# A change to a kernel

A Trainium2 kernel in raw Bass. Each change is traced through the code before it is run; then its result is given, and at the end why.

## The inputs

From the reference program:

~~~python
kernel_name = 'mk_audio_tower_d2_tok_audfeat1024_r4_10583d'
~~~

The reference program's inputs, by name, type and shape:

~~~text
x: float32 [64, 64, 256]
L0_tok_W1: float32 [1024, 256]
L0_tok_b1: float32 [256]
L0_tok_W2: float32 [256, 256]
L0_tok_b2: float32 [256]
L0_attn_w_q: float32 [256, 256]
L0_attn_w_k: float32 [256, 256]
L0_attn_w_v: float32 [256, 256]
L0_attn_w_o: float32 [256, 256]
L0_ffn_w_gate: float32 [256, 8]
L0_ffn_w_expert: float32 [256, 256]
L0_ffn_b_expert: float32 [256]
L1_attn_phazor_real: float32 [256]
L1_attn_phazor_imag: float32 [256]
L1_attn_phazor_init_real: float32 [256]
L1_attn_phazor_init_imag: float32 [256]
L1_attn_last_conv_real: float32 [256]
L1_attn_last_conv_imag: float32 [256]
L1_ffn_Wg: float32 [256, 8]
L1_ffn_W1: float32 [8, 256, 512]
L1_ffn_W2: float32 [8, 256, 512]
L1_ffn_W3: float32 [8, 512, 256]
~~~

## The kernel

This version passes the check below. Parts that the changes do not touch are left out, as marked.

~~~python
from contextlib import ExitStack
import concourse.bass as bass
from concourse import mybir
F32 = mybir.dt.float32
BF16 = mybir.dt.bfloat16
I32 = mybir.dt.int32
ALU = mybir.AluOpType
ACT = mybir.ActivationFunctionType
AX = mybir.AxisListType.X
def audio_tower_kernel(
    nc, x, W1, b1, W2, b2, w_q, w_k, w_v, w_o, w_gate, w_expert, b_expert,
    ph_re, ph_im, pi_re, pi_im, lc_re, lc_im, Wg, M1, M2, M3, out,
):
    P = 128
    B, V, T_IN = x.shape
    DM = W1.shape[1]
    CH = DM // P
    STRIDE = 8
    L = T_IN // STRIDE
    NTOK = B * L
    TILES = NTOK // P
    TS = 4
    STEPS = TILES // TS
    SB = B // STEPS
    SN = TS * P
    BT = P // L
    NH = 16
    HD = DM // NH
    DBLK = DM // 32
    VW = HD + 1
# ... lines 31 to 36 left out
    MAGIC = 12582912.0
    SLOTS = (2 * NTOK + E * (P - 1)) // P
    EARLY = 2 * TS
    FIRST = TILES - TS
    FULL_EARLY, FULL = ((2 * n * P - E * (P - 1) + P - 1) // P for n in (EARLY, FIRST))
# ... lines 42 to 46 left out
    assert L == 32 and BT == TS and HD == 16 and STEPS == 4 and SLOTS % 2 == 1 and FULL % 2 == 1
    xs = nc.dram_tensor("mixture_rows_in", [NTOK, DM], F32, kind="Internal").ap()
# ... lines 49 to 52 left out
    with ExitStack() as ctx:
        def sb(name, shape, dt=F32):
            return ctx.enter_context(nc.sbuf_tensor(name, shape, dt))
        def sem(name):
            return ctx.enter_context(nc.semaphore(name))
# ... lines 58 to 79 left out
        b1c = sb("b1c", [P, CH])
# ... lines 81 to 87 left out
        wm = sb("wm", [P, 4])
        wmi = sb("wmi", [P, 4])
        wsum = sb("wsum", [P, 4])
        H = sb("H", [P, TILES, DM])
# ... lines 92 to 110 left out
        X4 = [part(m, 0, TS * DM).rearrange("p (t d) -> p t d", t=TS) for m in (Eb, PT, x1, vtok)]
        VX_W = BT * TS * NH * VW
        W1s = part(M1s, VX_W, STRIDE * DM).rearrange("p (r d) -> p r d", r=STRIDE)
        h1T = part(M1s, VX_W + STRIDE * DM, CH * SN).rearrange("p (c n) -> p c n", c=CH)
        xin = part(M3s, 0, 2 * SB * T_IN).rearrange("p (u b t) -> p u b t", u=2, b=SB)
# ... lines 116 to 121 stand in the diff
        wter = PT[:].rearrange("p a h k -> p (a h k)").bitcast(BF16).rearrange("p (w c n) -> p w c n", w=4, c=CH)
        uR = [part(ktok, u * CH * SN, CH * SN) for u in range(2)]
        uI = part(qtok, 0, CH * SN)
        ra = part(N3, 0, 8 * TILES * E).rearrange("p (s t e) -> p s t e", s=8, t=TILES)
        biases = part(N3, 0, 2 * DM).rearrange("p (a d) -> p a d", a=2)
# ... lines 127 to 155 left out
        def stats(n):
            return {k: sb(f"{k}_{n}", s) for k, s in dict(
# ... lines 158 to 165 left out
        sv = sb("sv", [P, 20, CH])
        CT = sb("CT", [P, CH, L + 1])
        ST = sb("ST", [P, CH, L + 1])
        Wr = sb("Wr", [P, CH, L])
        Wi = sb("Wi", [P, CH, L])
        tmpT = sb("tmpT", [P, 4, CH, L])
# ... lines 172 to 191 left out
        bank = [psum[:, i, :] for i in range(8)]
        def banks(i):
            return psum[:, i:i + 2, :].rearrange("p a b -> p (a b)")
        d_w1, d_x0, d_x1, d_w2, d_b, d_att = (
            sem(n) for n in "d_w1 d_x0 d_x1 d_w2 d_b d_att".split())
        d_we, d_vec, d_moe, d_m3, d_vp = (
            sem(n) for n in "d_we d_vec d_moe d_m3 d_vp".split())
        d_xs = [sem(f"d_xs{i}") for i in range(STEPS)]
        d_copied, d_fetch0, d_fetch1, d_deliver, d_zero = (
            sem(n) for n in "d_copied d_fetch0 d_fetch1 d_deliver d_zero".split())
        d_acc = [sem(f"d_acc{i}") for i in range(STEPS)]
        v_gate_table, v_gate_slot, p_gate_table = (
            sem(n) for n in "v_gate_table v_gate_slot p_gate_table".split())
        g_const, g_pow, g_input_im, g_turned, v_state_re, v_state_im = (
            sem(n) for n in "g_const g_pow g_input_im g_turned v_state_re v_state_im".split())
        g_decay = sem("g_decay")
        v_tile, v_dst, v_ssm_added = (sem(n) for n in "v_tile v_dst v_ssm_added".split())
        v_chain, v_ask, v_batch_in, v_xq_rows, v_batch_att, v_oq_rows = (
            sem(n) for n in "v_chain v_ask v_batch_in v_xq_rows v_batch_att v_oq_rows".split())
        v_att_added, v_norm2, v_scales, v_qk, v_less_max, v_probsT = (
            sem(n) for n in "v_att_added v_norm2 v_scales v_qk v_less_max v_probsT".split())
        v_att_rows, v_abs_sum, v_ternary, v_ssm_out, v_mask = (
            sem(n) for n in "v_att_rows v_abs_sum v_ternary v_ssm_out v_mask".split())
        v_mask2, v_slot_expert, v_exp, v_gated, v_gate_in = (
            sem(n) for n in "v_mask2 v_slot_expert v_exp v_gated v_gate_in".split())
        v_logit_gap, v_norm3_in, v_norm4_in, v_columns_read, v_hot, v_row, v_src = (
            sem(n) for n in "v_logit_gap v_norm3_in v_norm4_in v_columns_read v_hot v_row v_src".split())
        v_kept, v_ffn_added, v_ranked, v_scan_in = (sem(n) for n in "v_kept v_ffn_added v_ranked v_scan_in".split())
        v_norm1_in, v_att_scale, a_norm1, a_att_quant, a_in_quant, a_norm2 = (
            sem(n) for n in "v_norm1_in v_att_scale a_norm1 a_att_quant a_in_quant a_norm2".split())
        p_abs_sum, p_ternaryT, p_layer1, p_layer2, p_batch_in, p_xqT = (
            sem(n) for n in "p_abs_sum p_ternaryT p_layer1 p_layer2 p_batch_in p_xqT".split())
        p_qkv, p_scores, p_values, p_batch_att, p_oqT, p_proj = (
            sem(n) for n in "p_qkv p_scores p_values p_batch_att p_oqT p_proj".split())
        p_norm2T, p_expert, p_places, p_places2, p_norm3T, p_ssm_rows = (
            sem(n) for n in "p_norm2T p_expert p_places p_places2 p_norm3T p_ssm_rows".split())
        p_norm4T, p_logits, p_slotT, p_up_h, p_up_g, p_actT = (
            sem(n) for n in "p_norm4T p_logits p_slotT p_up_h p_up_g p_actT".split())
        p_down, p_table = (
            sem(n) for n in "p_down p_table".split())
        a_norm3, a_norm4, a_ternaryT, a_pad, a_hidden, a_xqT = (
            sem(n) for n in "a_norm3 a_norm4 a_ternaryT a_pad a_hidden a_xqT".split())
        a_qkv, a_exp, a_oqT, a_norm2T, a_norm3T, a_norm4T = (
            sem(n) for n in "a_qkv a_exp a_oqT a_norm2T a_norm3T a_norm4T".split())
        a_pair_gate, a_gate, a_decay, a_slotT, a_silu, a_actT = (
# ... lines 237 to 244 stand in the diff
                eng.wait_ge(s, n)
        def done(slot, lag):
            return max(0, min(STEPS, slot - lag + 1))
        def together_of(i):
# ... lines 249 to 253 left out
        LAGS = range(6)
        A_LAG, B_LAG, C_LAG, D_LAG, N_LAG, S_LAG = LAGS
        SLOTS_OF_STEPS = STEPS + C_LAG
        @block.sync
# ... lines 258 to 271 stand in the diff
            sp.dma_start(W2s[:], W2.rearrange("(c p) d -> p c d", p=P)).then_inc(d_w2, 16)
            load_x(1)
            sp.dma_start(WE[:, :, 0:DM], w_expert.rearrange("(c p) d -> p c d", p=P)).then_inc(d_we, 16)
# ... lines 275 to 283 stand in the diff
            for i in range(STEPS):
                sp.wait_ge(a_qkv, TS * (i + 1))
                if i > 0:
                    sp.wait_ge(p_values, BT * i)
                for b in range(BT):
                    for t in range(TS):
                        sp.dma_start(Vx[32 * t:32 * t + 32, b, t].rearrange("k h n -> k (h n)"),
# ... lines 291 to 297 stand in the diff
                    sp.dma_start(M2s[:], M2.rearrange("e (c p) h -> p e c h", p=P)).then_inc(d_moe, 16)
            sp.wait_ge(p_values, BT * STEPS)
            sp.wait_ge(p_layer2, TS * STEPS)
            sp.dma_start(M1s[:], M1.rearrange("e (c p) h -> p e c h", p=P)).then_inc(d_moe, 16)
            for i in range(STEPS):
                sp.wait_ge(a_norm4, TS * (i + 1))
                sp.dma_start(xs_tiles[:, TS * i:TS * (i + 1), :], X4[i]).then_inc(d_xs[i], 16)
                sp.wait_ge(v_ssm_added, i + 1)
                sp.dma_start(acc_tiles[:, TS * i:TS * (i + 1), :], H[:, TS * i:TS * (i + 1), :]).then_inc(d_acc[i], 16)
            sp.wait_ge(d_deliver, 16 * MIXED)
            sp.dma_start(out_rows.rearrange("(p r) d -> p (r d)", p=P),
                         acc[0:NTOK, :].rearrange("(p r) d -> p (r d)", p=P)).then_inc(d_copied, 16)
            sp.wait_ge(d_copied, 16)
            sp.wait_ge(d_deliver, 16 * SLOTS)
        @block.gpsimd
        def _(pool):
            gp = nc.gpsimd
            gp.iota(row_no[:], pattern=[[1, P]], base=0, channel_multiplier=0,
                    allow_small_or_imprecise_dtypes=True).then_inc(g_const, 1)
            for t, v in ((ident_b, 0.0), (ident, 0.0), (tri_b, 1.0), (batch_mean, 1.0 / L), (ones_e, 1.0),
                         (ones, 1.0), (ones_b, 1.0), (mhalf, -0.5), (mask2, 0.0), (zeros, 0.0)):
                gp.memset(t if t is zeros else t[:], v).then_inc(g_const, 1)
            gp.iota(rank_w[:], pattern=[[-1, E]], base=E, channel_multiplier=0,
                    allow_small_or_imprecise_dtypes=True).then_inc(g_const, 1)
            gp.iota(slot_no[:], pattern=[[1, SLOTS]], base=0, channel_multiplier=0,
                    allow_small_or_imprecise_dtypes=True).then_inc(g_const, 1)
            pool.wait_ge(g_const, 13)
            for t in (ident_b, ident):
                gp.affine_select(out=t[:], in_=t[:], compare_op=ALU.not_equal, fill=1.0, base=0,
                                 pattern=[[-1, P]], channel_multiplier=1).then_inc(g_const, 1)
            gp.affine_select(out=tri_b[:], in_=tri_b[:], compare_op=ALU.is_ge, fill=0.0, base=0,
                             pattern=[[1, P]], channel_multiplier=-1).then_inc(g_const, 1)
            bm = batch_mean[:].rearrange("p (a b) -> p a b", b=L)
            gp.affine_select(out=bm, in_=bm, compare_op=ALU.is_ge, fill=0.0, base=0,
                             pattern=[[-L, BT], [0, L]], channel_multiplier=1).then_inc(g_const, 1)
            pool.wait_ge(g_const, 17)
            gp.affine_select(out=bm, in_=bm, compare_op=ALU.is_ge, fill=0.0, base=L - 1,
                             pattern=[[L, BT], [0, L]], channel_multiplier=-1).then_inc(g_const, 1)
            gp.memset(vtok[:], 1.0).then_inc(g_const, 1)
            gp.memset(Vx, 0.0).then_inc(g_const, 1)
            gp.iota(row_p[:], pattern=[[0, 1]], base=0, channel_multiplier=1,
                    allow_small_or_imprecise_dtypes=True).then_inc(g_const, 1)
            gp.iota(tile_no[:], pattern=[[0, 2], [P, TILES]], base=P, channel_multiplier=0,
                    allow_small_or_imprecise_dtypes=True).then_inc(g_const, 1)
            gp.iota(unread[:], pattern=[[-NTOK, 2]], base=NTOK + P, channel_multiplier=1,
                    allow_small_or_imprecise_dtypes=True).then_inc(g_const, 1)
            gp.iota(expert_no[:], pattern=[[1, E]], base=0, channel_multiplier=0,
                    allow_small_or_imprecise_dtypes=True).then_inc(g_const, 1)
# ... lines 346 to 350 left out
            power(sv[:, 3, :], sv[:, 2, :])
            def cbl(u):
                return u.rearrange("p (c b l) -> p c b l", c=CH, l=L)
            def table(a):
                return a.rearrange("p c (a l) -> p c a l", a=1).to_broadcast([P, CH, SB, L])
# ... lines 356 to 359 left out
            def turn_re(i):
                uRs = uR[i % 2]
                pool.wait_ge(v_state_re, i + 1)
                gp.tensor_tensor(cbl(uRs), cbl(uRs), table(CT[:, :, 0:L]), ALU.mult).then_inc(g_turned, 1)
            def turn_im(i):
                pool.wait_ge(v_state_im, i + 1)
                gp.tensor_tensor(cbl(uI), cbl(uI), table(ST[:, :, 0:L]), ALU.mult).then_inc(g_turned, 1)
            for slot in range(SLOTS_OF_STEPS):
                iA, iB, iC, iD, iN, iS = (step_of(slot, lag) for lag in LAGS)
                if iA == 0:
                    pool.wait_ge(a_decay, 1)
                    gp.memset(RT, 0.0).then_inc(g_decay, 1)
                    pool.wait_ge(g_decay, 1)
                    rt = RT.rearrange("p (c b l) -> p c b l", c=CH, l=L)
                    for c in range(CH):
                        gp.tensor_scalar(rt[:, c, :, 1:L], rt[:, c, :, 1:L], sv[:, 4, c:c + 1], None, ALU.add
# ... lines 376 to 409 left out
            def fetch(j):
# ... lines 411 to 421 left out
                rows = xs[0:(EARLY if j < FULL_EARLY else FIRST) * P, :] if j < FULL else xs
                gp.indirect_dma_start(xrow[:, j % 2, :], None, rows,
                                      bass.IndirectOffsetOnAxis(ap=src_i[:, j:j + 1], axis=0)
                                      ).then_inc((d_fetch0, d_fetch1)[j % 2], 16)
            def deliver(j):
# ... lines 427 to 433 left out
                elif j < FULL:
                    to = acc[0:FIRST * P, :]
                elif j < MIXED:
# ... lines 437 to 460 left out
                    rstd_norm4(3)
                if j > 0:
                    deliver(j - 1)
            deliver(SLOTS - 1)
# ... lines 465 to 494 stand in the diff
                    a.activation(Eb[:, b % 2], Eb[:, b % 2], ACT.Exp).then_inc(a_exp, 1)
            def gate_exp(i):
                act.wait_ge(v_gate_in, i + 1)
                a.activation(r0[:, 3], r0[:, 2], ACT.Exp).then_inc(a_gate, 1)
            def norm(S, i, rows, ready, signal):
                act.wait_ge(ready, i + 1)
                for t in range(TS):
                    a.activation(rows[:, t, :], H[:, TS * i + t, :], ACT.Identity, bias=S["am"][:, t:t + 1],
                                 scale=S["rstd"][:, t:t + 1]).then_inc(signal, 1)
            def att_columns(i):
                act.wait_ge(p_oqT, i + 1)
                wait(act, p_proj, TS * i)
                a.activation(oqT[:].rearrange("p c n -> p (c n)"), bank[3].bitcast(BF16), ACT.Copy).then_inc(a_oqT, 1)
            def att_quant(i):
                act.wait_ge(v_att_scale, i + 1)
                for t in range(TS):
                    r = a.activation(O[i % 2][:, t, :], O[i % 2][:, t, :], ACT.Copy, bias=MAGIC,
                                     scale=SD["s"][:, t:t + 1])
                r.then_inc(a_att_quant, 1)
            def norm2_rows(i):
                act.wait_ge(v_norm2, i + 1)
                for t in range(TS):
                    a.activation(O[i % 2][:, t, :], H[:, TS * i + t, :], ACT.Identity, bias=SD["am"][:, t:t + 1],
                                 scale=SD["rstd"][:, t:t + 1]).then_inc(a_norm2, 1)
            def norm2_columns(i):
                act.wait_ge(p_norm2T, i + 1)
                a.activation(xT.rearrange("p c n -> p (c n)"), banks(0), ACT.Copy).then_inc(a_norm2T, 1)
            def expert_rows(i, tiles=range(TS)):
                wait(act, v_ffn_added, i)
                for t in tiles:
                    act.wait_ge(p_expert, TS * i + t + 1)
                    a.activation(EO[:, t, :], bank[6 + t % 2][:, 0:DE], ACT.Copy).then_inc(a_expert, 1)
            def keys_masked(i):
                act.wait_ge(v_qk, i + 1)
                kT = ktok[:, 1, :].rearrange("p (t n k) -> p t n k", t=TS, n=DBLK)
                for h in range(2):
                    r = a.activation(KT[:, :, :, 32 * h:32 * (h + 1)], kT, ACT.Copy, scale=head_mask[:, h:h + 1])
                r.then_inc(a_k_masked, 1)
# ... lines 533 to 550 stand in the diff
                    gate_exp(iN)
                if together:
                    act.wait_ge(v_norm1_in, together_of(iB))
                    wait(act, p_expert, TS * done(slot - 1, D_LAG))
                    wait(act, v_xq_rows, iB)
                    for t in range(TS):
                        r = a.activation(x1[:, t, :], H[:, TS * iB + t, :], ACT.Identity, bias=nm1[:, t:t + 1],
                                         scale=SB1["rstd"][:, t:t + 1])
                    r.then_inc(a_norm1, 1)
                    att_quant(iD)
                elif iD is not None:
                    att_quant(iD)
                if iN is not None and (iN <= 1):
                    gate_exp(iN)
                if iC is not None and (together or iA is None):
                    exps(iC, range(0, 2))
                if together:
                    act.wait_ge(v_scales, iB + 1)
# ... lines 569 to 582 stand in the diff
                                     ).then_inc(a_ternaryT, 1)
                if iD is not None:
                    att_columns(iD)
                if iB is not None:
                    act.wait_ge(p_xqT, iB + 1)
                    wait(act, p_qkv, TS * iB)
                    a.activation(xqT[:].rearrange("p c n -> p (c n)"), bank[4].bitcast(BF16), ACT.Copy).then_inc(a_xqT, 1)
                if iA is not None and iA > 0:
                    hidden(1)
                if iC is not None and iN is None:
                    exps(iC, range(2, BT))
                if iA is not None and iC is not None:
                    embed(iA)
                if iB is not None:
# ... lines 597 to 599 left out
                    if iB == 0:
                        act.wait_ge(g_const, 19)
                    for t in range(TS):
                        act.wait_ge(p_qkv, TS * iB + t + 1)
                        qk = bank[(3, 5)[t % 2]]
                        a.activation(qtok[:, t, :], qk[:, 0:DM], ACT.Copy, scale=SB1["sw"][:, 0, t:t + 1])
                        a.activation(ktok[:, 0, DM * t:DM * (t + 1)], qk[:, DM:2 * DM], ACT.Copy,
                                     scale=SB1["sw"][:, 1, t:t + 1])
                        a.activation(vtok[:, t, :, 0:HD],
                                     bank[(2, 4)[t % 2]][:, 0:DM].rearrange("p (h d) -> p h d", d=HD),
                                     ACT.Copy, scale=SB1["sw"][:, 2, t:t + 1]).then_inc(a_qkv, 1)
                if iA is not None and iA > 0 and iC is None:
                    embed(iA)
                if iC is not None and iN is not None:
                    exps(iC, range(2, BT))
                if iN is not None:
# ... lines 616 to 620 left out
                    a.activation(xT3, banks(0), ACT.Copy).then_inc(a_norm3T, 1)
# ... lines 622 to 634 left out
            def norm4_columns(i):
                act.wait_ge(p_norm4T, i + 1)
                wait(act, p_logits, i)
                a.activation(x4T[i].rearrange("p c n -> p (c n)"), banks(0), ACT.Copy).then_inc(a_norm4T, 1)
            def table_rows(n):
                act.wait_ge(v_hot, n + 1)
                a.activation(tables[n][:, :, :, 1, :], in_slot[n], ACT.Copy, scale=row_p[:, 0:1]).then_inc(a_part, 1)
            def gap_exp(n, ts):
                act.wait_ge(v_logit_gap, n)
                a.activation(rs[:, 4, ts], rs[:, 3, ts], ACT.Exp).then_inc(a_pair_gate, 1)
# ... lines 645 to 662 left out
            a.activation(xT3, banks(4), ACT.Copy).then_inc(a_norm3T, 1)
# ... lines 664 to 668 left out
            def last_norm3_columns():
                act.wait_ge(p_norm3T, STEPS)
                act.wait_ge(v_columns_read, 1)
                for c in range(CH):
                    r = a.activation(xT3[:, SN * c:SN * (c + 1)], bank[(1, 7)[c]], ACT.Copy)
# ... lines 674 to 677 left out
            def late_norm4_columns(i):
                act.wait_ge(p_norm4T, i + 1)
                act.wait_ge(p_logits, i)
                for c in range(CH):
                    r = a.activation(x4T[i][:, c, :], bank[(1, 7)[c]], ACT.Copy)
                r.then_inc(a_norm4T, 1)
            def slot_rows(j, u):
                act.wait_ge(p_slotT, j + 1)
                a.activation(xrT[:, u].rearrange("p c n -> p (c n)"), bank[0][:, 0:DM], ACT.Copy).then_inc(a_slotT, 1)
# ... lines 687 to 689 left out
            def slot_act(j, u):
                act.wait_ge(p_actT, j + 1)
                a.activation(actT[:, u].rearrange("p c n -> p (c n)"), bank[4 + u], ACT.Copy).then_inc(a_actT, 1)
            def slot_out(j):
# ... lines 694 to 701 left out
                a.activation(yrow[:, j % 4, :], bank[6][:, 0:DM], ACT.Copy, scale=gate_slot[:, j:j + 1]
# ... lines 703 to 737 left out
        def _(dve):
            v = nc.vector
            chain = [0]
            def ln(ins):
                chain[0] += 1
                ins.then_inc(v_chain, 1)
                return chain[0]
            def own(n=None):
                dve.wait_ge(v_chain, chain[0] if n is None else n)
            asked = [0]
            def ask(ins):
                asked[0] += 1
# ... lines 750 to 768 stand in the diff
            ln(v.tensor_tensor(bias_rest, biases, hi, ALU.subtract))
            own()
            ln(v.tensor_copy(mid, bias_rest))
            ln(v.tensor_scalar(bias3[:], hi, ident[:, 0:1], None, ALU.mult))
            own()
            ln(v.tensor_tensor(bias_rest, bias_rest, mid, ALU.subtract))
# ... lines 775 to 780 stand in the diff
            ln(v.tensor_tensor(t[5], pr, pr, ALU.mult))
            ln(v.tensor_tensor(t[6], pim, pim, ALU.mult))
            ln(v.tensor_scalar(t[7], pr, -1.0, None, ALU.mult))
            ln(v.tensor_scalar(t[8], pim, -1.0, None, ALU.mult))
            own()
# ... lines 786 to 792 stand in the diff
            own()
            ln(v.tensor_tensor(t[9], t[9], t[10], ALU.add))
            own()
            ln(v.reciprocal(t[11], t[9]))
# ... lines 797 to 799 left out
            own()
            ln(v.tensor_tensor(t[12], t[12], t[10], ALU.add))
            own()
            ln(v.tensor_tensor(t[14], t[12], t[12], ALU.mult))
# ... lines 804 to 821 stand in the diff
                ln(v.memset(CT[:, :, 0:1], 1.0))
                ln(v.memset(ST[:, :, 0:1], 0.0))
                ln(v.tensor_tensor(CT[:, :, 1:2], one(t[12]), one(t[3]), ALU.mult))
                ln(v.tensor_tensor(ST[:, :, 1:2], one(t[13]), one(t[3]), ALU.mult))
                own()
                n = 1
                while n < L:
                    cn = CT[:, :, n:n + 1].to_broadcast([P, CH, n])
                    sn = ST[:, :, n:n + 1].to_broadcast([P, CH, n])
# ... lines 831 to 841 left out
                bc = lambda k: one(vec[:, k, :]).to_broadcast([P, CH, L])
                ln(v.tensor_tensor(q[0], CT[:, :, 0:L], bc(2), ALU.mult))
                ln(v.tensor_tensor(q[1], ST[:, :, 0:L], bc(3), ALU.mult))
                ln(v.tensor_tensor(q[2], CT[:, :, 0:L], bc(3), ALU.mult))
                ln(v.tensor_tensor(q[3], ST[:, :, 0:L], bc(2), ALU.mult))
# ... lines 847 to 859 left out
                dve.wait_ge(a_decay, 1)
                ln(v.tensor_tensor(t[18], t[14], t[4], ALU.mult))
                ln(v.scalar_tensor_tensor(t[19], t[16], -1.0, t[4], ALU.mult, ALU.mult))
            def norm_stats(S, rows, written=None):
                read = []
                for t_ in range(TS):
                    if written is not None and t_ < TS - 1:
                        own(written[t_])
                    elif written is not None:
                        dve.wait_ge(*written[t_])
                    read.append(ln(v.bn_stats(S["st"][:, t_, :], rows(t_))))
# ... lines 871 to 879 left out
            def scales(S, rows, weights, signal, later=0):
                ln(v.tensor_reduce(S["am"][:], rows, AX, ALU.max, apply_absolute_value=True))
# ... lines 882 to 887 left out
                inverse = ln(v.reciprocal(S["s"][:], S["sa"][:]))
                for n_, (w_, extra) in enumerate(weights):
                    ln(v.tensor_scalar(S["sw"][:, n_, :], S["sa"][:], wm[:, w_:w_ + 1], extra, ALU.mult, ALU.mult))
# ... lines 891 to 894 left out
            def row_max(i, b):
                dve.wait_ge(p_scores, BT * i + b + 1)
                return ln(v.tensor_reduce(mx[:, b % 2, :], score_rows(b), AX, ALU.max))
            def less_max(i, b, found):
                own(found)
                wait(dve, v_probsT, BT * i + b - 1)
                m = mx[:, b % 2, :].rearrange("p (h a) -> p h a", a=1).to_broadcast([P, NH, 32])
# ... lines 902 to 913 left out
            te = lambda a_: a_.rearrange("p (t a) -> p t a", a=1).to_broadcast([P, a_.shape[-1], E])
            rw = lambda n_: rank_w[:].rearrange("p (a e) -> p a e", a=1).to_broadcast([P, n_, E])
# ... lines 916 to 1052 left out
            def att_quant(i):
                dve.wait_ge(a_att_quant, i + 1)
                wait(dve, p_oqT, i)
                v.tensor_scalar(oq[:], O[i % 2][:], MAGIC, 127.0, ALU.subtract, ALU.min).then_inc(v_oq_rows, 1)
# ... lines 1057 to 1068 left out
            def att_norm2(i):
# ... lines 1070 to 1073 left out
                for t_ in range(TS):
                    r = v.tensor_scalar(O[i % 2][:, t_, :], H[:, TS * i + t_, :], SD["mv"][:, t_, 0:1],
                                        SD["rstd"][:, t_:t_ + 1], ALU.subtract, ALU.mult)
                r.then_inc(v_norm2, 1)
            def in_stats(i):
                dve.wait_ge(a_embed, i + 1)
                norm_stats(SB1, lambda t_: H[:, TS * i + t_, :])
# ... lines 1081 to 1089 left out
            def att_rows(i):
                dve.wait_ge(p_values, BT * (i + 1))
                wait(dve, p_norm2T, i - 1)
                HB = NH // 4
                rows = [bank[2 + k][:, 0:HB * TS * VW].rearrange("p (h t n) -> p h t n", h=HB, t=TS)
                        for k in range(4)]
                recs = [rec[:, :, HB * k:HB * (k + 1)].rearrange("p t (h a) -> p h t a", a=1) for k in range(4)]
                sums = [ln(v.reciprocal(recs[k], rows[k][:, :, :, HD:VW])) for k in range(4)]
                for k in range(4):
                    own(sums[k])
                    r = v.tensor_tensor(O[i % 2][:, :, HB * HD * k:HB * HD * (k + 1)].rearrange("p t (h d) -> p h t d", d=HD),
                                        rows[k][:, :, :, 0:HD], recs[k].to_broadcast([P, HB, TS, HD]), ALU.mult)
                r.then_inc(v_att_rows, 1)
                dve.wait_ge(v_att_rows, i + 1)
            for slot in range(SLOTS_OF_STEPS):
                iA, iB, iC, iD, iN, iS = (step_of(slot, lag) for lag in LAGS)
# ... lines 1106 to 1123 left out
                elif iB is not None:
                    batch_var()
                if iN is not None and (iN <= 1):
                    dve.wait_ge(g_const, 24)
# ... lines 1128 to 1132 left out
                if iB is not None:
                    if not together:
                        mean, r_ = SB1["mv"][:, :, 0], SB1["rstd"]
                        for t_ in range(TS):
                            ln(v.tensor_scalar(x1[:, t_, :], H[:, TS * iB + t_, :], mean[:, t_:t_ + 1],
# ... lines 1138 to 1145 left out
                    if not together:
                        dve.wait_ge(v_scales, iB + 1)
                        for t_ in range(TS):
                            ln(v.tensor_scalar(x1[:, t_, :], x1[:, t_, :], SB1["s"][:, t_:t_ + 1], MAGIC,
# ... lines 1150 to 1154 left out
                if iB is not None:
                    wait(dve, p_xqT, iB)
                    v.tensor_scalar(xq[:], x1[:], MAGIC, 127.0, ALU.subtract, ALU.min).then_inc(v_xq_rows, 1)
# ... lines 1158 to 1161 left out
                        dve.wait_ge(a_k_masked, STEPS)
                        dve.wait_ge(g_decay, 1 + CH)
                    state_re(iS)
                if iC is not None:
# ... lines 1166 to 1172 stand in the diff
                if iN is not None:
                    answered()
                    minus_mean(SE, v_norm3_in)
                if iD is not None:
# ... lines 1177 to 1184 left out
                values_first = iA is not None and iC is not None
# ... lines 1186 to 1197 left out
            eb = lambda a_, n_: a_.rearrange("p (a e) -> p a e", a=1).to_broadcast([P, n_, E])
            kt = lambda a_, n_: a_.rearrange("p k (t a) -> p k t a", a=1).to_broadcast([P, 2, a_.shape[2], n_])
# ... lines 1200 to 1206 left out
            def top_one(lo, n, z):
# ... lines 1208 to 1211 left out
                ln(v.tensor_reduce(rs[:, 0, ts], fresh, AX, ALU.max))
# ... lines 1213 to 1224 left out
            def whole(out, counts, half):
                own(ln(v.tensor_scalar(out, counts, half, P * MAGIC, ALU.add, ALU.add)))
                own(ln(v.tensor_scalar(out, out, P * MAGIC, 1.0 / P, ALU.subtract, ALU.mult)))
            def first_slots(counts, n, ts):
# ... lines 1229 to 1245 left out
                pairs = ln(v.tensor_tensor(ra[:, 5:7, 0:n], ra[:, 0:2, 0:n], ra[:, 4:5, 0:n].to_broadcast([P, 2, n, E]),
# ... lines 1247 to 1250 left out
                where = ln(v.tensor_reduce(rs[:, 5:7, 0:n], ra[:, 5:7, 0:n], AX, ALU.add))
# ... lines 1252 to 1254 left out
                near = ln(v.tensor_scalar(slot_in[:, :, 0:n], rs[:, 5:7, 0:n], -(P - 1) / 2, P * MAGIC, ALU.add, ALU.add))
# ... lines 1256 to 1258 left out
                slots = ln(v.tensor_scalar(slot_in[:, :, 0:n], slot_in[:, :, 0:n], P * MAGIC, 1.0 / P,
# ... lines 1260 to 1263 left out
                rows = row_in_slot(0, n)
# ... lines 1265 to 1548 left out
                slot_gate(2 * t_ + FULL + 1, 0)
        @block.tensor
        def _(pe):
            mm = nc.tensor.matmul
            tr = nc.tensor.transpose
# ... lines 1554 to 1570 stand in the diff
                              xr[:, i % 2, r].rearrange("p b l -> p (b l)"),
                              start=(n == 0), stop=(n == STRIDE - 1))
                if hi == STRIDE:
                    last.then_inc(p_layer1, 1)
            def layer2(i):
                pe.wait_ge(a_hidden, CH * (i + 1))
                if i == 0:
                    pe.wait_ge(d_w2, 16)
                    pe.wait_ge(v_biases, 1)
                for t in range(TS):
                    z = bank[6 + t // 2][:, DM * (t % 2):DM * (t % 2 + 1)]
                    for c in range(CH):
                        mm(z, h1T[:, c, P * t:P * (t + 1)], W2s[:, c, :], start=(c == 0), stop=False)
                    mm(z, ones_b[:], bias3[:, 0, :], start=False, stop=True).then_inc(p_layer2, 1)
            def scores(i, slot, batches):
# ... lines 1586 to 1588 left out
                for b in batches:
                    wait(pe, v_less_max, BT * i + b - 1)
                    for n in range(DBLK):
                        for t in range(TS):
                            last = mm(bank[b % 2][32 * t:32 * t + 32, 64 * n:64 * n + 64],
# ... lines 1594 to 1596 left out
            def values(i, slot, batches):
# ... lines 1598 to 1605 left out
                for h in range(NH):
                    w = TS * VW
                    for b in batches:
                        last = mm(bank[2 + h // 4][32 * b:32 * b + 32, w * (h % 4):w * (h % 4 + 1)],
# ... lines 1610 to 1630 left out
            def logits(i, z):
                pe.wait_ge(a_norm4T, i + 1)
                for t in range(TS):
                    for c in range(CH):
                        last = mm(z[:, E * t:E * (t + 1)], x4T[i][:, c, P * t:P * (t + 1)],
                                  Wgs[:, c, :], start=(c == 0), stop=(c == CH - 1))
                last.then_inc(p_logits, 1)
            def places0(i, to):
# ... lines 1639 to 1642 left out
                mm(z, tri_b[:], mk[:, here:here + TS, :], start=True, stop=False)
                for n in range(here):
                    mm(z, ones_b[:], mk[:, n:n + 1, :].to_broadcast([P, TS, E]), start=False, stop=False)
                for t in range(TS - 1):
                    last = mm(z[:, t + 1:TS, :], ones_b[:], mk[:, here + t:here + t + 1, :].to_broadcast([P, TS - 1 - t, E]),
                              start=False, stop=(t == TS - 2))
                last.then_inc(p_places, 1)
            def att_mean(i):
                pe.wait_ge(v_batch_att, i + 1)
                mm(bank[3][:, 0:2 * TS], batch_mean[:], SD["bs"][:].rearrange("p a t -> p (a t)"),
# ... lines 1653 to 1660 left out
            def att_proj(i):
                pe.wait_ge(a_oqT, i + 1)
                for t in range(TS):
                    for c in range(CH):
                        last = mm(bank[6 + t // 2][:, DM * (t % 2):DM * (t % 2 + 1)], oqT[:, c, P * t:P * (t + 1)],
# ... lines 1666 to 1675 left out
            def expert_rows(i, tiles=range(TS)):
                pe.wait_ge(a_norm2T, i + 1)
                pe.wait_ge(v_att_added, i + 1)
                for t in tiles:
                    wait(pe, a_expert, TS * i + t - 1)
                    z = bank[6 + t % 2]
                    mm(z[:, 0:DE], xT[:, 0, P * t:P * (t + 1)], WE[:, 0, :], start=True, stop=False)
                    mm(z[:, 0:DM], ones_b[:], bias3[:, 1, :], start=False, stop=False)
                    mm(z[:, 0:DE], xT[:, 1, P * t:P * (t + 1)], WE[:, 1, :], start=False, stop=True
                       ).then_inc(p_expert, 1)
            def batch_mean_in(i, slot):
                pe.wait_ge(v_batch_in, i + 1)
                wait(pe, v_att_rows, done(slot - 1, C_LAG))
                mm(bank[2][:, 0:TS], batch_mean[:], SB1["bs"][:, 0, :], start=True, stop=True).then_inc(p_batch_in, 1)
# ... lines 1690 to 1698 left out
            def qkv(i, slot):
# ... lines 1700 to 1705 left out
                for t in range(TS):
                    wait(pe, a_qkv, TS * i + t - 1)
                    for c in range(CH):
                        mm(bank[(3, 5)[t % 2]], xqT[:, c, P * t:P * (t + 1)],
                           WT[:, c, 0:2, :].rearrange("p w d -> p (w d)"), start=(c == 0), stop=(c == CH - 1))
                    for c in range(CH):
# ... lines 1712 to 1726 stand in the diff
                for w in range(4):
                    for o in range(CH):
# ... lines 1729 to 1740 stand in the diff
            scores(0, 2, range(0, 2))
            layer1(2, 0, 3, 6)
            batch_mean_in(1, 2)
            layer1(2, 0, 6)
            scores(0, 2, range(2, BT))
            layer1(2, 1, 0, 2)
            in_columns(1)
            layer1(2, 1, 2)
# ... lines 1749 to 1752 left out
            layer1(3, 0, 0, 5)
# ... lines 1754 to 1756 left out
            layer1(3, 0, 5)
            scores(1, 3, range(0, 2))
            layer1(3, 1, 0, 2)
            batch_mean_in(2, 3)
            layer1(3, 1, 2, 5)
            scores(1, 3, range(2, BT))
            layer1(3, 1, 5, 7)
            att_columns(0)
            layer1(3, 1, 7)
# ... lines 1766 to 1779 left out
            pe.wait_ge(a_embed, STEPS)
            expert_rows(0)
            for slot in range(STEPS, SLOTS_OF_STEPS):
                iA, iB, iC, iD, iN, iS = (step_of(slot, lag) for lag in LAGS)
# ... lines 1784 to 1823 left out
            def places2(n, lo, hi, counted, z):
                pe.wait_ge(v_mask2, n + 1)
                w = hi - lo + counted
                zt = z[:, 0:w * E].rearrange("p (t e) -> p t e", e=E)
                mm(zt, tri_b[:], mask2[:, lo:lo + w, :], start=True, stop=False)
                for t in range(lo + w - 1):
                    here = max(t + 1, lo)
                    last = mm(zt[:, here - lo:w, :], ones_b[:], mask2[:, t:t + 1, :].to_broadcast([P, lo + w - here, E]),
# ... lines 1832 to 2013 left out
~~~

## The check

Each version is built for the chip and then run in the instruction-level simulator with its race detector on. The run must end, and the outputs must be finite and agree with the reference within bounds. A version can fail by a data race, a semaphore race, a deadlock, NaN or inf, wrong values, a read of memory that it has not written, or a refusal by the build. The simulator fills memory that was never written with NaN and refuses most reads of bytes that still belong to an earlier tile.

## Change 1, to the kernel above

~~~diff
--- before.py
+++ after.py
@@ -116,6 +116,7 @@
         xr = part(M2s, 0, 2 * STRIDE * SN).rearrange("p (u r b l) -> p u r b l", u=2, r=STRIDE, b=SB)
         xin_r = xin.rearrange("p u b (l r) -> p u r b l", r=STRIDE)
         RH = 3
+        HB = SB // 2
         Vx = part(M1s, 0, BT * TS * NH * VW).rearrange("p (b t h n) -> p b t h n", b=BT, t=TS, h=NH)
         xT = part(x1, 0, CH * SN).rearrange("p (c n) -> p c n", c=CH)
         wraw = part(KT, 0, 4 * CH * DM).rearrange("p (w n) -> p w n", w=4)
@@ -237,8 +238,8 @@
             sem(n) for n in "a_pair_gate a_gate a_decay a_slotT a_silu a_actT".split())
         a_slot_out, a_embed, a_expert, a_k_masked, a_part = (
             sem(n) for n in "a_slot_out a_embed a_expert a_k_masked a_part".split())
-        a_sorted, v_biases, a_plane, v_plane = (
-            sem(n) for n in "a_sorted v_biases a_plane v_plane".split())
+        a_sorted, v_biases, a_plane, v_plane, v_weight_scale, a_weights, d_b1 = (
+            sem(n) for n in "a_sorted v_biases a_plane v_plane v_weight_scale a_weights d_b1".split())
         block = ctx.enter_context(nc.Block())
         def wait(eng, s, n):
             if n > 0:
@@ -258,14 +259,15 @@
         def _(sp):
             w1_v = W1.rearrange("(v s r) d -> s v r d", s=2, r=STRIDE)
             xv = x.rearrange("b v t -> v b t")
-            def load_x(i):
+            def load_x(i, lo=0, hi=SB):
                 s_x = (d_x0, d_x1)[i % 2]
-                sp.dma_start(xin[0:64, i % 2], xv[:, SB * i:SB * (i + 1), :]).then_inc(s_x, 16)
-                sp.dma_start(xin[64:128, i % 2, :, 0:T_IN - STRIDE],
-                             xv[:, SB * i:SB * (i + 1), STRIDE:T_IN]).then_inc(s_x, 16)
-            load_x(0)
+                rows = xv[:, SB * i + lo:SB * i + hi, :]
+                sp.dma_start(xin[0:64, i % 2, lo:hi], rows).then_inc(s_x, 16)
+                sp.dma_start(xin[64:128, i % 2, lo:hi, 0:T_IN - STRIDE], rows[:, :, STRIDE:T_IN]).then_inc(s_x, 16)
             for s in range(2):
                 sp.dma_start(W1s[64 * s:64 * s + 64], w1_v[s]).then_inc(d_w1, 16)
+            for h in range(2):
+                load_x(0, HB * h, HB * (h + 1))
             for n, w in enumerate((w_q, w_k, w_v, w_o)):
                 sp.dma_start(wraw[:, n, :].rearrange("p (c i) -> p c i", c=CH),
                              w.rearrange("(c p) i -> p c i", p=P)).then_inc(d_att, 16)
@@ -275,9 +277,9 @@
             sp.dma_start(WE[:, :, DM:], w_gate.rearrange("(c p) d -> p c d", p=P)).then_inc(d_we, 16)
             sp.dma_start(Wgs[:], Wg.rearrange("(c p) d -> p c d", p=P)).then_inc(d_we, 16)
             for i in range(2, STEPS):
-                sp.wait_ge(a_plane, RH)
+                sp.wait_ge(a_plane, 2 * RH)
                 wait(sp, a_sorted, i - 2)
-                sp.wait_ge(v_plane, (STRIDE - RH) * (i - 1))
+                sp.wait_ge(v_plane, (STRIDE - RH) * i)
                 load_x(i)
             sp.wait_ge(g_const, 20)
             sp.dma_start(acc[NTOK:NTOK + P, :], zeros).then_inc(d_zero, 16)
@@ -291,7 +293,7 @@
                                      vtok[32 * b:32 * b + 32, t].rearrange("k h n -> k (h n)")).then_inc(d_vp, 16)
                 if i == 1:
                     sp.wait_ge(a_sorted, STEPS - 1)
-                    sp.wait_ge(v_plane, (STRIDE - RH) * STEPS)
+                    sp.wait_ge(v_plane, (STRIDE - RH) * (STEPS + 1))
                     sp.dma_start(M3s[:], M3.rearrange("e (c p) d -> p e c d", p=P)).then_inc(d_m3, 16)
                 if i == 2:
                     sp.wait_ge(p_layer1, CH * STEPS)
@@ -465,30 +467,33 @@
         @block.scalar
         def _(act):
             a = nc.scalar
-            def pad(i):
-                act.wait_ge((d_x0, d_x1)[i % 2], 32 * (i // 2 + 1))
-                a.activation(xin[64:128, i % 2, :, T_IN - STRIDE:T_IN],
-                             xin[64:128, i % 2, :, T_IN - STRIDE - 1:T_IN - STRIDE].to_broadcast([64, SB, STRIDE]),
+            def pad(i, lo=0, hi=SB):
+                a.activation(xin[64:128, i % 2, lo:hi, T_IN - STRIDE:T_IN],
+                             xin[64:128, i % 2, lo:hi, T_IN - STRIDE - 1:T_IN - STRIDE].to_broadcast([64, hi - lo, STRIDE]),
                              ACT.Copy).then_inc(a_pad, 1)
+            def pad_next(i):
+                act.wait_ge((d_x0, d_x1)[i % 2], 32 * (i // 2 + (1 if i % 2 else 2)))
+                pad(i)
+            def sort_first(h):
+                act.wait_ge(d_x0, 32 * (h + 1))
+                pad(0, HB * h, HB * (h + 1))
+                act.wait_ge(a_pad, h + 1)
+                for r in range(RH):
+                    a.activation(xr[:, 0, r, HB * h:HB * (h + 1)], xin_r[:, 0, r, HB * h:HB * (h + 1)], ACT.Copy
+                                 ).then_inc(a_plane, 1)
             def sort_x(i):
-                act.wait_ge(a_pad, i + 1)
-                if i == 0:
-                    for r in range(RH):
-                        a.activation(xr[:, 0, r], xin_r[:, 0, r], ACT.Copy).then_inc(a_plane, 1)
-                    return
+                act.wait_ge(a_pad, i + 2)
                 wait(act, p_layer1, CH * (i - 1))
                 a.activation(xr[:, i % 2, 0:RH], xin_r[:, i % 2, 0:RH], ACT.Copy).then_inc(a_sorted, 1)
+            act.dma_start(biases[:, 0, :], b2.partition_broadcast(P)).then_inc(d_b, 16)
+            act.dma_start(biases[:, 1, :], b_expert.partition_broadcast(P)).then_inc(d_b, 16)
             for n, v in enumerate((ph_re, ph_im, pi_re, pi_im, lc_re, lc_im)):
                 act.dma_start(vec[:, n, :], v.rearrange("(c p) -> p c", p=P),
                               allow_slow_non_contiguous=True).then_inc(d_vec, 16)
-            act.dma_start(b1c[:], b1.rearrange("(c p) -> p c", p=P), allow_slow_non_contiguous=True).then_inc(d_b, 16)
-            act.dma_start(biases[:, 0, :], b2.partition_broadcast(P)).then_inc(d_b, 16)
-            act.dma_start(biases[:, 1, :], b_expert.partition_broadcast(P)).then_inc(d_b, 16)
-            pad(0)
-            sort_x(0)
-            act.wait_ge(v_exp, 1)
-            a.activation(sv[:, 4, :], sv[:, 5, :], ACT.Exp, scale=-1.0).then_inc(a_decay, 1)
-            act.wait_ge(d_b, 48)
+            act.dma_start(b1c[:], b1.rearrange("(c p) -> p c", p=P), allow_slow_non_contiguous=True).then_inc(d_b1, 16)
+            sort_first(0)
+            sort_first(1)
+            act.wait_ge(d_b1, 16)
             def exps(i, batches):
                 for b in batches:
                     act.wait_ge(v_less_max, BT * i + b + 1)
@@ -533,18 +538,34 @@
             for slot in range(SLOTS_OF_STEPS):
                 iA, iB, iC, iD, iN, iS = (step_of(slot, lag) for lag in LAGS)
                 together = iB is not None and iD is not None
+                def embed(i):
+                    for k in range(2):
+                        act.wait_ge(p_layer2, TS * i + 2 * (k + 1))
+                        r = a.activation(H[:, TS * i + 2 * k:TS * i + 2 * k + 2, :].rearrange("p t d -> p (t d)"),
+                                         bank[6 + k], ACT.Copy)
+                    r.then_inc(a_embed, 1)
                 def hidden(c):
                     act.wait_ge(p_layer1, CH * iA + c + 1)
                     wait(act, p_layer2, TS * iA)
                     a.activation(h1T[:, c, :], bank[6 + c], ACT.Relu, bias=b1c[:, c:c + 1]).then_inc(a_hidden, 1)
-                if iA is not None:
+                if iA == 0:
+                    hidden(0)
+                    act.wait_ge(v_weight_scale, 1)
+                    for w in range(4):
+                        r = a.activation(wraw[:, w, :], wraw[:, w, :], ACT.Copy, bias=MAGIC, scale=wmi[:, w:w + 1])
+                    r.then_inc(a_weights, 1)
+                    hidden(1)
+                    act.wait_ge(v_exp, 1)
+                    a.activation(sv[:, 4, :], sv[:, 5, :], ACT.Exp, scale=-1.0).then_inc(a_decay, 1)
+                    pad_next(1)
+                    embed(0)
+                    sort_x(1)
+                elif iA is not None:
                     if iA + 1 < STEPS:
-                        pad(iA + 1)
+                        pad_next(iA + 1)
                     if iC is not None and not together:
                         exps(iC, range(0, 2))
                     hidden(0)
-                    if iA == 0:
-                        hidden(1)
                     if iA + 1 < STEPS:
                         sort_x(iA + 1)
                 if iN is not None and not (iN <= 1):
@@ -569,14 +590,7 @@
                     for t in range(TS):
                         r = a.activation(x1[:, t, :], x1[:, t, :], ACT.Copy, bias=MAGIC, scale=SB1["s"][:, t:t + 1])
                     r.then_inc(a_in_quant, 1)
-                def embed(i):
-                    for k in range(2):
-                        act.wait_ge(p_layer2, TS * i + 2 * (k + 1))
-                        r = a.activation(H[:, TS * i + 2 * k:TS * i + 2 * k + 2, :].rearrange("p t d -> p (t d)"),
-                                         bank[6 + k], ACT.Copy)
-                    r.then_inc(a_embed, 1)
                 if iA == 0:
-                    embed(0)
                     for c in range(CH):
                         act.wait_ge(p_ternaryT, c + 1)
                         a.activation(WT[:, c].rearrange("p w d -> p (w d)"), bank[4 + c].bitcast(BF16), ACT.Copy
@@ -750,19 +764,23 @@
                 ins.then_inc(v_ask, 1)
             def answered(later=0):
                 dve.wait_ge(g_pow, asked[0] - later)
+            def sort_first(h):
+                dve.wait_ge(a_pad, h + 1)
+                for r in range(RH, STRIDE):
+                    v.tensor_copy(xr[:, 0, r, HB * h:HB * (h + 1)], xin_r[:, 0, r, HB * h:HB * (h + 1)]
+                                  ).then_inc(v_plane, 1)
             def sort_x(i):
-                dve.wait_ge(a_pad, i + 1)
+                dve.wait_ge(a_pad, i + 2)
                 wait(dve, p_layer1, CH * (i - 1))
                 for r in range(RH, STRIDE):
                     v.tensor_copy(xr[:, i % 2, r], xin_r[:, i % 2, r]).then_inc(v_plane, 1)
-            sort_x(0)
+            sort_first(0)
             dve.wait_ge(g_const, 17)
             ln(v.tensor_reduce(head_sum[:], ident[:].rearrange("p (b d) -> p b d", d=HD), AX, ALU.add))
             own()
             ln(v.tensor_reduce(head_mask[:], head_sum[:].rearrange("p (n h) -> p h n", h=2), AX, ALU.add))
-            dve.wait_ge(d_att, 64)
-            v.tensor_reduce(wsum[:], wraw, AX, ALU.add, apply_absolute_value=True).then_inc(v_abs_sum, 1)
-            dve.wait_ge(d_b, 48)
+            sort_first(1)
+            dve.wait_ge(d_b, 32)
             hi, mid = bias_part[:, 0], bias_part[:, 1]
             ln(v.tensor_copy(hi, biases))
             own()
@@ -775,6 +793,8 @@
             ln(v.scalar_tensor_tensor(bias3[:], mid, ident[:, 1:2], bias3[:], ALU.mult, ALU.add))
             own()
             v.scalar_tensor_tensor(bias3[:], bias_rest, ident[:, 2:3], bias3[:], ALU.mult, ALU.add).then_inc(v_biases, 1)
+            dve.wait_ge(d_att, 64)
+            v.tensor_reduce(wsum[:], wraw, AX, ALU.add, apply_absolute_value=True).then_inc(v_abs_sum, 1)
             dve.wait_ge(d_vec, 96)
             pr, pim = vec[:, 0, :], vec[:, 1, :]
             t = [sv[:, k, :] for k in range(20)]
@@ -786,7 +806,9 @@
             v.tensor_tensor(t[5], t[5], t[6], ALU.add).then_inc(v_exp, 1)
             ln(v.tensor_tensor(t[7], t[7], pr, ALU.max))
             ln(v.tensor_tensor(t[8], t[8], pim, ALU.max))
-            own()
+            dve.wait_ge(p_abs_sum, 1)
+            own(ln(v.tensor_scalar(wm[:], bank[2][:, 0:4], 1.0 / (DM * DM), 1e-5, ALU.mult, ALU.max)))
+            v.reciprocal(wmi[:], wm[:]).then_inc(v_weight_scale, 1)
             ln(v.tensor_tensor(t[9], t[7], t[8], ALU.max))
             own()
             ln(v.tensor_scalar(t[10], t[9], 0.0, None, ALU.is_equal))
@@ -804,18 +826,12 @@
             ln(v.tensor_tensor(t[15], t[13], t[13], ALU.mult))
             own()
             ask(v.tensor_tensor(t[2], t[14], t[15], ALU.add))
-            dve.wait_ge(p_abs_sum, 1)
-            ln(v.tensor_scalar(wm[:], bank[2][:, 0:4], 1.0 / (DM * DM), 1e-5, ALU.mult, ALU.max))
-            own()
-            ln(v.reciprocal(wmi[:], wm[:]))
-            own()
-            for w in range(4):
-                ln(v.tensor_scalar(wraw[:, w, :], wraw[:, w, :], wmi[:, w:w + 1], MAGIC, ALU.mult, ALU.add))
-            own()
+            dve.wait_ge(a_weights, 1)
             allw = wraw.rearrange("p w n -> p (w n)")
             ln(v.tensor_scalar(allw, allw, MAGIC, 1.0, ALU.subtract, ALU.min))
             own()
             v.tensor_scalar(wter.rearrange("p w c n -> p (w c n)"), allw, -1.0, None, ALU.max).then_inc(v_ternary, 1)
+            sort_x(1)
             one = lambda a_: a_.rearrange("p (c a) -> p c a", a=1)
             def ssm_tables():
                 answered()
@@ -1166,7 +1182,7 @@
                     turn(iC, 0)
                     turn(iC, 1)
                     minus_max_pair(iC, 2)
-                if iA is not None and iA + 1 < STEPS:
+                if iA is not None and 0 < iA < STEPS - 1:
                     sort_x(iA + 1)
                 if iB == 0:
                     ssm_tables()
@@ -1554,17 +1570,24 @@
             def keep_busy(n, z):
                 for _ in range(n):
                     mm(z, ident_b[:], bias3[:].rearrange("p a d -> p (a d)"), start=True, stop=True)
+            order = list(range(RH, STRIDE)) + list(range(RH))
+            def layer1_first(h, c):
+                for n, r in enumerate(order):
+                    if c == 0 and r < RH:
+                        pe.wait_ge(a_plane, RH * h + r + 1)
+                    elif c == 0:
+                        pe.wait_ge(v_plane, (STRIDE - RH) * h + r - RH + 1)
+                    last = mm(bank[6 + c][:, HB * L * h:HB * L * (h + 1)], W1s[:, r, P * c:P * (c + 1)],
+                              xr[:, 0, r, HB * h:HB * (h + 1)].rearrange("p b l -> p (b l)"),
+                              start=(n == 0), stop=(n == STRIDE - 1))
+                if h == 1:
+                    last.then_inc(p_layer1, 1)
             def layer1(i, c, lo=0, hi=STRIDE):
                 if c == 0 and lo == 0:
-                    if i == 0:
-                        pe.wait_ge(d_w1, 32)
                     wait(pe, a_embed, i)
-                order = list(range(RH, STRIDE)) + list(range(RH))
                 for n, r in list(enumerate(order))[lo:hi]:
                     if c == 0 and r >= RH:
-                        pe.wait_ge(v_plane, (STRIDE - RH) * i + r - RH + 1)
-                    elif c == 0 and i == 0:
-                        pe.wait_ge(a_plane, r + 1)
+                        pe.wait_ge(v_plane, (STRIDE - RH) * (i + 1) + r - RH + 1)
                     elif c == 0 and r == 0:
                         pe.wait_ge(a_sorted, i)
                     last = mm(bank[6 + c], W1s[:, r, P * c:P * (c + 1)],
@@ -1712,15 +1735,16 @@
                         last = mm(bank[(2, 4)[t % 2]][:, 0:DM], xqT[:, c, P * t:P * (t + 1)],
                                   WT[:, c, 2, :], start=(c == 0), stop=(c == CH - 1))
                     last.then_inc(p_qkv, 1)
-            pe.wait_ge(g_const, 8)
-            pe.wait_ge(d_x0, 32)
-            for _ in range(52):
+            pe.wait_ge(g_const, 19)
+            for _ in range(96):
                 mm(bank[2][:, 0:P], ones_b[:], ones_b[:], start=True, stop=True)
-            layer1(0, 0)
-            pe.wait_ge(g_const, 19)
+            pe.wait_ge(d_w1, 32)
+            layer1_first(0, 0)
+            layer1_first(0, 1)
+            layer1_first(1, 0)
             pe.wait_ge(v_abs_sum, 1)
             mm(bank[2][:, 0:4], ones[:], wsum[:], start=True, stop=True).then_inc(p_abs_sum, 1)
-            layer1(0, 1)
+            layer1_first(1, 1)
             layer2(0)
             pe.wait_ge(v_ternary, 1)
             for c in range(CH):
@@ -1729,12 +1753,12 @@
                         last = tr(bank[4 + c].bitcast(BF16)[:, DM * w + P * o:DM * w + P * (o + 1)],
                                   wter[:, w, o, P * c:P * (c + 1)], ident_b[:])
                 last.then_inc(p_ternaryT, 1)
-            layer1(1, 0, 0, 4)
+            layer1(1, 0, 0, 6)
             batch_mean_in(0, 1)
-            layer1(1, 0, 4)
-            layer1(1, 1, 0, 3)
+            layer1(1, 0, 6)
+            layer1(1, 1, 0, 5)
             in_columns(0)
-            layer1(1, 1, 3)
+            layer1(1, 1, 5)
             qkv(0, 1)
             layer2(1)
             layer1(2, 0, 0, 3)
~~~

### Trace

1. The diff, in order.
- `HB = SB // 2` is a new constant. New semaphores: `v_weight_scale`, `a_weights`, `d_b1`.
- Sync: `load_x(i, lo, hi)`; W1 goes first, then input 0 in two halves, all on `d_x0`. The thresholds on `a_plane` and `v_plane` are shifted.
- Scalar: `pad`, `pad_next`, `sort_first` and `sort_x` on `xin`/`xr` with `a_pad`, `a_plane`, `a_sorted`. `b1c` moves to `d_b1`. The weight rounding and the decay Exp move into slot 0, and `embed` moves earlier within it.
- Vector: `sort_first` in two halves; the abs-sum moves after the biases; `wm`/`wmi` are made earlier; the `wraw` rounding moves to Scalar; `sort_x(1)` moves before the loop.
- Tensor: `layer1_first` on banks 6 and 7; 96 warm-up matmuls on bank 2; changed split points for `layer1(1, ...)`.

2. Sizes. TS = 4 and P = 128 give SN = 512. With L = 32, SB = SN / L = 16, so HB = 8 and HB * L = 256. `bank[6 + c][:, 256h:256h+256]` stays inside one 512-column bank. `att_rows` assigns its own `HB = NH // 4`, but that is local to the function, so the outer 8 is what both `sort_first` functions see.

3. Does `start=True` in the second half damage the first? The Trainium skill's PSUM page says a first matmul clears the written-bits of the whole bank, not the data. PE order is (0,0), (0,1), (1,0), (1,1). Each group of eight finishes before the next group in its bank opens, so half 0 of bank 6 is complete when (1,0) clears the bits. The data stays, and no later matmul adds to it. `if h == 1: last.then_inc(p_layer1, 1)` yields 1 after bank 6 is full and 2 after bank 7. Sound.

4. Plane counts. Scalar `sort_first` gives `a_plane` 3, then 6; Vector gives `v_plane` 5, then 10. `layer1_first(1, 0)` waits `v_plane` 6..10 and `a_plane` 4..6. `layer1(1, ...)` waits 5*2 + r - 2, that is 11..15, met by `sort_x(1)`. For `load_x(2)` the waits are 6 and 10; for `load_x(3)`, `a_sorted` 1 and 15. The M3 load waits 25, the total after four inputs. `a_pad` runs 1, 2 (halves), 3, 4, 5, and `sort_x(i)` waits i + 2. All agree.

5. Input semaphore totals. `d_x0` receives 64 for input 0 and 32 for input 2. `pad_next(2)` waits 32*(1+2) = 96; `pad_next(1)` waits 32 on `d_x1`; `pad_next(3)` waits 64. The finals agree.

6. What about the intermediate wait? Sync issues
`for h in range(2): load_x(0, HB * h, HB * (h + 1))`, four DMAs, each `.then_inc(s_x, 16)` with `s_x` = `d_x0`. Nothing stands between the second and third: no wait on `d_x0`, `a_pad` or `a_plane`. So all four can be in flight on one semaphore.
Scalar `sort_first(0)` does `act.wait_ge(d_x0, 32 * (h + 1))`, that is 32 out of an eventual 64.

7. Can 32 be reached without half 0 landed? The skill's DMA page says each participating engine posts its own +1, that completion is not FIFO per issuing engine, and that with two DMAs in flight on one semaphore an intermediate threshold can be filled by the later one's early increments. Here half 1's two DMAs can supply part of the 32 while a share of half 0 is still outstanding. The wait can thus be met by different increments. Sharing the Sync queue does not order them; the page denies exactly that.

8. What would read too early? `pad(0, 0, 8)` reads `xin[64:128, 0, 0:8, T_IN - 9]`, and the three Copy activations read `xin_r[:, 0, r, 0:8]`. On Vector, `sort_first(0)` waits only `a_pad` 1, which inherits the same weak order. No other line orders those reads after half 0. The second call waits 64, the full total, and is sound. In the old code only two DMAs stood before the wait for 32, and `load_x(2)` came after the sorting signals, so that 32 was a total; the split makes it a partial count.

9. Other shared DMA semaphores touched: `d_w1` waits 32, its total; `d_b` now has two DMAs and waits 32, a total; `d_b1` waits 16, a total; `d_att` 64, a total. Only `d_x0` has the partial threshold.

10. Does slot 0 deadlock? Scalar: `hidden(0)` needs `p_layer1` 1, from (1,0). Then `v_weight_scale` needs `p_abs_sum`, which PE issues right after (1,0) once `v_abs_sum` is in. Vector reaches that after `sort_first(1)`, the biases and `d_att`. Then `hidden(1)` needs (1,1), which has no new wait. `v_exp` precedes `v_weight_scale` on Vector. `embed(0)` needs `layer2(0)`, which needs `a_hidden` 2 and `v_biases`. Vector waits `a_weights`, then in `sort_x(1)` `a_pad` 3, which comes from `pad_next(1)` and needs only `d_x1` after the decay. No cycle.

11. Weight rounding. The abs-sum read of `wraw` precedes `v_abs_sum`, PE, `p_abs_sum`, the Vector scale and `v_weight_scale`, so Scalar's in-place write is ordered behind it. `wm` is waited with `own(ln(...))` before `reciprocal`, and that wait also covers `t[7]` and `t[8]`, whose `own()` was removed. Vector's read of `wraw` follows `a_weights`. A Copy with immediate bias MAGIC and a per-partition scale is legal. A single-rounding multiply-add can differ from two roundings only near ties; a small effect.

12. PSUM sharing: `hidden(0)` reads bank 6 while PE can write bank 7; `layer2(0)` writes both only after `a_hidden` 2. Bank 2's sum is read after `p_abs_sum`. No collision.

13. Weighing. Counts, bank use and slot-0 order close. The one fault is the wait for 32 on `d_x0` with four DMAs in flight: an ambiguous wait, independent of the data. Its form is a semaphore race, with a data race on `xin` as its consequence. The remaining doubt is whether the detector treats DMAs of one queue as completing in order. The forecast is a failure reported as a semaphore race at `sort_first(0)`.

Verdict before the run: it fails with a semaphore race (chance of passing: 20 in 100).

### Result

The version failed with a semaphore race.

~~~text
SemaphoreRace: Activation (I-659) waits for semaphore $101 d_x0 >= 32, which can be met by SP (I-54) (incremented it to 16), SP (I-55) (incremented it to 32) and also by SP (I-56) (incremented it to 48), SP (I-57) (incremented it to 64): on hardware the wait may pass after either.
~~~

## Trying a fix

Steps 6 and 7 found this. `sort_first(0)` is the `d_x0 >= 32` wait, I-659. I-54 and I-55 bring half 0 to 32; I-56 and I-57 bring half 1 to 64, with nothing ordering them later. Half 1 needs its own semaphore, which keeps all four loads unblocked.

~~~diff
--- before.py
+++ after.py
@@ -239,6 +239,6 @@
         a_slot_out, a_embed, a_expert, a_k_masked, a_part = (
             sem(n) for n in "a_slot_out a_embed a_expert a_k_masked a_part".split())
-        a_sorted, v_biases, a_plane, v_plane, v_weight_scale, a_weights, d_b1 = (
-            sem(n) for n in "a_sorted v_biases a_plane v_plane v_weight_scale a_weights d_b1".split())
+        a_sorted, v_biases, a_plane, v_plane, v_weight_scale, a_weights, d_b1, d_xh = (
+            sem(n) for n in "a_sorted v_biases a_plane v_plane v_weight_scale a_weights d_b1 d_xh".split())
         block = ctx.enter_context(nc.Block())
         def wait(eng, s, n):
@@ -261,5 +261,5 @@
             xv = x.rearrange("b v t -> v b t")
             def load_x(i, lo=0, hi=SB):
-                s_x = (d_x0, d_x1)[i % 2]
+                s_x = d_xh if lo > 0 else (d_x0, d_x1)[i % 2]
                 rows = xv[:, SB * i + lo:SB * i + hi, :]
                 sp.dma_start(xin[0:64, i % 2, lo:hi], rows).then_inc(s_x, 16)
@@ -473,8 +473,8 @@
                              ACT.Copy).then_inc(a_pad, 1)
             def pad_next(i):
-                act.wait_ge((d_x0, d_x1)[i % 2], 32 * (i // 2 + (1 if i % 2 else 2)))
+                act.wait_ge((d_x0, d_x1)[i % 2], 32 * (i // 2 + 1))
                 pad(i)
             def sort_first(h):
-                act.wait_ge(d_x0, 32 * (h + 1))
+                act.wait_ge((d_x0, d_xh)[h], 32)
                 pad(0, HB * h, HB * (h + 1))
                 act.wait_ge(a_pad, h + 1)
~~~

Half 0 alone brings `d_x0` to 32 and half 1 alone brings `d_xh` to 32. Input 2 adds 32 to `d_x0` only after `a_plane` 6 and `v_plane` 10, so `pad_next(2)` must now wait for 64. Odd inputs keep 32 and 64 on `d_x1`. One more semaphore is a small risk, the others being a reader of `d_x0` in a left-out line and a fault hidden in the reordered slot 0. A pass is likely. Chance of passing: 87 in 100.

The patched version passed the check.

The pass confirms that a wait on each half's own total of 32 removes the race, and that `pad_next(2)` at 64 agrees with the new counts; the patched version was not run on a chip. The patch cures the fault: all four loads still issue without a wait between them, and the split stays. It costs one semaphore, `d_xh`. The `pad_next` hunk was not run alone.

## Why change 1 failed

The deciding rule is stated on the Trainium skill's DMA page and by the message: with several DMAs in flight on one semaphore, a partial threshold does not say which have landed. The kernel before the change had only two DMAs in flight there, 32 was their total, and `load_x(2)` waited for the sorting signals.

A chip is exposed too. The page reports stale data on trn2 when in-flight DMAs shared a semaphore; here `pad` and the plane copies could read `xin` before half 0 has landed. That is not run on a chip.

The trace in hindsight. The forecast before the first run was right, and steps 6 and 7 decided it. Recounted, the totals of the failing version hold: `a_plane` 6, `v_plane` 10, 15 and 25, `a_pad` up to 5, `d_x0` 64 plus 32 making 96. In the patched version `d_x0` ends at 64 and `d_xh` at 32.

The result settles step 13's doubt whether the checker takes one queue's DMAs as completing in order: it does not. The pass of the patched version, which changes only the semaphores and waits of the input loads, bears out in the simulator steps 3 and 10 on bank reuse and deadlock. It also shows no data race on the banks of step 12, while the listed check names no test for bank collisions. Step 11's remark on ties was an estimate; the pass shows only that any effect stays within the bounds. No second fault was named.

To carry over. When a load is split into pieces that are consumed separately, count every DMA that can be in flight on its semaphore at each wait. A wait for less than that total is safe only if each increment that it does not count is ordered after the wait, or after the increments that it counts. Issuing all the pieces from one queue does not give that order. Where the pieces should stay in flight together, give each its own semaphore; otherwise, issue the later piece only behind a wait for the earlier one's full count.
